# A change to a kernel

A Trainium2 kernel in Tile. Each change is traced through the code before it is run; then its result is given, and at the end why.

## The inputs

From the reference program:

~~~python
kernel_name = 'mk_conv_preact_d2_conv_nchw256_0e73cd'
~~~

The reference program's inputs, by name, type and shape:

~~~text
x: float32 [2, 256, 128, 128]
L0_conv_off_w1: float32 [18, 256, 3, 3]
L0_conv_def_w1: float32 [256, 1, 3, 3]
L0_conv_bw1: float32 [256]
L0_conv_bb1: float32 [256]
L0_conv_off_w2: float32 [18, 256, 3, 3]
L0_conv_def_w2: float32 [256, 1, 3, 3]
L0_conv_bw2: float32 [256]
L0_conv_bb2: float32 [256]
L0_conv_off_w3: float32 [18, 256, 3, 3]
L0_conv_def_w3: float32 [256, 1, 3, 3]
L0_conv_bw3: float32 [256]
L0_conv_bb3: float32 [256]
L0_conv_conv_w: float32 [256, 256, 1, 1]
L0_conv_conv_b: float32 [256]
L0_conv_n1_w: float32 [256]
L0_conv_n1_b: float32 [256]
L0_conv_n2_w: float32 [256]
L0_conv_n2_b: float32 [256]
L0_conv_mlp_w1: float32 [512, 256]
L0_conv_mlp_b1: float32 [512]
L0_conv_mlp_w2: float32 [256, 512]
L0_conv_mlp_b2: float32 [256]
L1_conv_weight: float32 [256, 256, 3, 3]
L1_conv_bias: float32 [256]
L1_conv_Wp: float32 [1]
L1_conv_Wn: float32 [1]
~~~

## The kernel

This version passes the check below. Parts that the changes do not touch are left out, as marked.

~~~python
from contextlib import ExitStack
import concourse.bass as bass
import concourse.tile as tile
from concourse import mybir
from concourse._compat import with_exitstack
from concourse.masks import make_identity
F32 = mybir.dt.float32
BF16 = mybir.dt.bfloat16
I32 = mybir.dt.int32
U32 = mybir.dt.uint32
AF = mybir.ActivationFunctionType
ALU = mybir.AluOpType
AX = mybir.AxisListType
PSUM = bass.MemoryType.PSUM
DRAM = bass.MemoryType.DRAM
P = 128
W = 128
H = 128
C = 256
KC = C // P
HID = 512
MC = HID // P
DILS = (1, 9, 12)
PAD = 12
WP = W + 2 * PAD
NTAP = 27
NOFF = 2 * NTAP
XROW = 96
NVAL = XROW + NTAP
LN_EPS = 1e-6
GN_EPS = 1e-5
THR = 13421773.0 / 2.0**28
THR_HI = 3277.0 / 2.0**16
THR_LO = THR - THR_HI
THR_HALF_ULP = 2.0**-29
REACH = 3
SR, SC = 3, 8
SA, SB = SR + 2 * REACH, SC + 2 * REACH
NSRC = SA * SB
NBLK = 17
SPX = SR * SC
SWID = NBLK * SC
SN = SR * SWID
STRIPS = range(-1, 44)
TROW, TCOL = 6, 6
TH, TW = 141, 142
PROW = 12
PH = H + 2 * PROW
FAR = 128.0
HALF = 9
YOFF = 23
YW = 176
Y1ROWS = 9
NST = 43
def _slots():
    side = lambda kx: [(b, ky, kx) for b in (2, 1) for ky in range(3)]
    near = lambda kx: [(0, ky, kx) for ky in range(3)]
    mid = [(b, ky, 1) for b in range(3) for ky in range(3)]
    return [side(0) + mid[:1], side(2), near(0) + mid[1:5], near(2) + mid[5:]]
SETS = _slots()
SLOTS = [t for s in SETS for t in s]
def natural(b, ky, kx):
    return b * 9 + kx * 3 + ky
def rows_hit(s, tap):
    b, ky, _ = tap
    y0 = SR * s - (ky - 1) * DILS[b]
    return y0 + SR > 0 and y0 < H
def cols_hit(j, tap):
    b, _, kx = tap
    x0 = SC * j - REACH - (kx - 1) * DILS[b]
    return x0 + SC > 0 and x0 < W
def runs_of(items, follows):
    out = []
    for it in items:
        if out and follows(out[-1][-1], it):
            out[-1].append(it)
        else:
            out.append([it])
    return out
@with_exitstack
def conv_preact_kernel(ctx: ExitStack, tc: tile.TileContext, t: dict, out: bass.AP):
    nc = tc.nc
    x = t["x"]
    NB = x.shape[0]
    const = ctx.enter_context(tc.tile_pool(name="const", bufs=1))
    scratch = ctx.enter_context(tc.tile_pool(name="scratch", bufs=1, space=DRAM))
    small = ctx.enter_context(tc.tile_pool(name="small", bufs=6))
    ident = const.tile([P, P], F32, name="ident")
    make_identity(nc, ident)
    mhalf = const.tile([P, 16], F32, name="mhalf")
    nc.vector.memset(mhalf, -0.5)
    def load(name, shape, src, pool=const):
        tl = pool.tile(shape, F32, name=name, tag=name, bufs=1)
        nc.sync.dma_start(tl, src)
        return tl
    def dram(ap, off, dims):
        return bass.AP(tensor=ap.tensor, offset=ap.offset + off, ap=dims)
    gmask = load("gmask", [P, P], t["gmask"])
    def stile(name, shape, dt=F32):
        return [scratch.tile(shape, dt, name=f"{name}{b}", tag=f"{name}{b}") for b in range(NB)]
    table = stile("table", [TH * TW, C])
    xplanes = stile("xplanes", [NTAP, PH * SWID])
    yplanes = stile("yplanes", [3 * NTAP, PH * SWID], BF16)
# ... lines 104 to 106 left out
    rowmax = const.tile([P, NB * H], F32, name="rowmax")
    def rsqrt(dst, var, eps):
        n = var.shape[1]
        ve = small.tile([P, n], F32, name="ve", tag="ve")
        nc.gpsimd.tensor_scalar(ve, var, eps, None, ALU.add)
        nc.gpsimd.tensor_tensor(dst, ve, mhalf[:, :n], ALU.pow)
    def group_norm(stats, name, ps):
        mv = small.tile([P, KC, 2], F32, name="gnmv", tag="gnmv", bufs=2)
        for k in range(KC):
            nc.vector.bn_aggr(mv[:, k, :], stats[:, k].rearrange("p n s -> p (n s)"))
        mean = const.tile([P, KC], F32, name=f"{name}_mean", tag=f"{name}_mean")
        rstd = const.tile([P, KC], F32, name=f"{name}_rstd", tag=f"{name}_rstd")
        pm = ps.tile([P, 512], F32, name="gnps", tag="gnps")
        nc.tensor.matmul(pm[:, 0:KC], lhsT=gmask, rhs=mv[:, :, 0], start=True, stop=True)
        nc.vector.tensor_copy(mean, pm[:, 0:KC])
        d = small.tile([P, KC], F32, name="gnd", tag="gnd", bufs=2)
        nc.vector.tensor_tensor(d, mv[:, :, 0], mean, ALU.subtract)
        nc.vector.tensor_tensor(d, d, d, ALU.mult)
        nc.vector.tensor_tensor(d, d, mv[:, :, 1], ALU.add)
        pv = ps.tile([P, 512], F32, name="gnps", tag="gnps")
        nc.tensor.matmul(pv[:, 0:KC], lhsT=gmask, rhs=d, start=True, stop=True)
        var = small.tile([P, KC], F32, name="gnvar", tag="gnvar", bufs=2)
        nc.vector.tensor_copy(var, pv[:, 0:KC])
        rsqrt(rstd, var, GN_EPS)
        return mean, rstd
    def normalise(dst, src, mean, rstd):
        nc.vector.tensor_scalar(dst, src, mean, rstd, ALU.subtract, ALU.mult)
    def margins(mg):
        zero = mg.tile([P, 14 * C], F32, name="zero")
# ... lines 136 to 138 left out
        far = mg.tile([64, run], F32, name="far")
        farb = mg.tile([64, run], BF16, name="farb")
        nc.vector.memset(far, FAR)
        nc.vector.memset(farb, FAR)
        for b in range(NB):
            tb = table[b]
            nc.gpsimd.dma_start(dram(tb, 0, [[12 * C, 71], [1, 12 * C]]), zero[0:71, 0 : 12 * C])
            nc.gpsimd.dma_start(
                dram(tb, (TROW + H) * TW * C, [[14 * C, 71], [1, 14 * C]]), zero[0:71, :]
            )
            nc.gpsimd.dma_start(
                dram(tb, TROW * TW * C, [[TW * C, H], [1, TCOL * C]]), zero[:, 0 : TCOL * C]
            )
            rest = TW - TCOL - W
            nc.gpsimd.dma_start(
                dram(tb, (TROW * TW + TCOL + W) * C, [[TW * C, H], [1, rest * C]]),
                zero[:, 0 : rest * C],
            )
            nc.gpsimd.dma_start(offd[b][H], zero[:, 0:NOFF])
            for i in range(3):
                nc.gpsimd.dma_start(dram(xplanes[b], i * 64 * run, [[run, 64], [1, run]]), far)
            for i in range(9):
                nc.gpsimd.dma_start(dram(yplanes[b], i * 64 * run, [[run, 64], [1, run]]), farb)
    def gn_input(b):
        with tc.tile_pool(name="gnload", bufs=3) as gp, tc.tile_pool(
            name="gnpsum", bufs=1, space=PSUM
        ) as ps:
            n = 8
            stats = gp.tile([P, KC, H * W // 512, 6], F32, name="stats1", tag="stats1", bufs=1)
            for g in range(H * W // 512 // n):
                for k in range(KC):
                    xt = gp.tile([P, n * 512], F32, name="xt", tag="xt")
# ... lines 171 to 176 left out
                    for j in range(n):
                        nc.vector.bn_stats(stats[:, k, g * n + j, :], xt[:, j * 512 : (j + 1) * 512])
            return group_norm(stats, f"gn1_{b}", ps)
    def offsets_phase(b, mean, rstd):
        G = 8
        NGR = H // G
        with tc.tile_pool(name="op", bufs=1) as op, tc.tile_pool(
            name="ops", bufs=2, space=PSUM
        ) as ps:
            offw = load(
# ... lines 187 to 189 left out
            xr = [op.tile([P, KC, G, WP], F32, name=f"xr{i}", tag=f"xr{i}") for i in range(3)]
            for xp in xr:
                nc.gpsimd.memset(xp[:, :, :, 0:PAD], 0.0)
                nc.gpsimd.memset(xp[:, :, :, PAD + W : WP], 0.0)
            Q = op.tile([P, H + 2 * PAD, 3 * NOFF], F32, name="Q")
            nc.gpsimd.memset(Q[:, 0:PAD, :], 0.0)
            nc.gpsimd.memset(Q[:, PAD + H :, :], 0.0)
            Qv = Q.rearrange("p r (t c n) -> p r t c n", t=3, c=2)
            tb = table[b]
            vals = [op.tile([P, G, NVAL], F32, name=f"val{i}", tag=f"val{i}") for i in range(2)]
            for v in vals:
                nc.gpsimd.memset(v, 0.0)
            def load_rows(g):
                for k in range(KC):
                    nc.sync.dma_start(
                        xr[g % 3][:, k, :, PAD : PAD + W],
                        x[b, k * P : (k + 1) * P, g * G : (g + 1) * G, :],
                    )
            def finish(g, vx, vy, half):
                rows = slice(PAD + g * G, PAD + (g + 1) * G)
                raw = op.tile([P, G, 2, NTAP], F32, name="raw", tag="raw", bufs=2)
                for br, d in enumerate(DILS):
                    n = slice(br * 9, br * 9 + 9)
                    o = raw[:, :, :, n]
                    def q(ty):
                        y0 = PAD + g * G + (ty - 1) * d
                        return Qv[:, y0 : y0 + G, ty, :, n]
                    nc.vector.tensor_tensor(o, q(0), q(1), ALU.add)
                    nc.vector.tensor_tensor(o, o, q(2), ALU.add)
# ... lines 219 to 222 left out
                am = op.tile([P, G, NOFF], F32, name="am", tag="am", bufs=1)
                nc.vector.scalar_tensor_tensor(am, flat, -1.0, flat, ALU.mult, ALU.max)
                mx = op.tile([P, G, NTAP], F32, name="mx", tag="mx", bufs=1)
                nc.vector.tensor_tensor(mx, am[:, :, 0:NTAP], am[:, :, NTAP:], ALU.max)
                nc.vector.tensor_reduce(
                    rowmax[:, b * H + g * G : b * H + (g + 1) * G], mx, AX.X, ALU.max
                )
                nc.vector.tensor_scalar(mx, mx, float(REACH), FAR, ALU.is_ge, ALU.mult)
                cl = op.tile([P, G, NOFF], F32, name="cl", tag="cl", bufs=2)
                nc.vector.tensor_scalar(cl, flat, -64.0, 64.0, ALU.max, ALU.min)
# ... lines 233 to 240 left out
                for i in range(3):
                    part = val[:, :, i * NTAP : (i + 1) * NTAP]
                    if i == 2:
                        nc.vector.tensor_copy(part, y)
                        break
                    pb = op.tile([P, G, NTAP], BF16, name="pb", tag="pb", bufs=2)
                    nc.vector.tensor_copy(pb, y)
                    nc.vector.tensor_copy(part, pb)
                    nc.vector.tensor_tensor(y, y, part, ALU.subtract)
                for r0 in range(0, G, 4):
                    vp = ps.tile([P, 512], F32, name="vp", tag="vp", bufs=1)
                    for r in range(4):
                        nc.tensor.transpose(
                            vp[0:NVAL, r * W : (r + 1) * W], val[:, r0 + r, :], ident
                        )
# ... lines 256 to 262 left out
            def write_planes(g0, vx, vy):
                y0 = g0 * G
                i = 0
                for run in runs_of(
                    SLOTS, lambda p, q: p[0] == q[0] and p[2] == q[2] and p[1] + 1 == q[1]
                ):
                    br, ky, kx = run[0]
                    d = DILS[br]
                    x0 = max(0, -REACH - (kx - 1) * d)
                    x1 = min(W, SWID - REACH - (kx - 1) * d)
                    n0 = natural(*run[0])
                    for q in range(4):
                        src, dst = (vy, yplanes[b]) if q < 3 else (vx, xplanes[b])
                        row = q % 3 * NTAP
                        off = (
                            (row + SLOTS.index(run[0])) * PH * SWID
                            + (y0 + (ky - 1) * d + PROW) * SWID
                            + x0 + (kx - 1) * d + REACH
                        )
                        (nc.sync, nc.gpsimd)[i % 2].dma_start(
                            dram(
                                dst, off,
                                [[(PH + d) * SWID, len(run)], [SWID, 2 * G], [1, x1 - x0]],
                            ),
                            src[row + n0 : row + n0 + len(run), :, x0:x1],
                        )
                        i += 1
            load_rows(0)
            vx = vy = None
            for g in range(NGR + 2):
                if g + 1 < NGR:
                    load_rows(g + 1)
                if g < NGR:
# ... lines 296 to 299 left out
                    ts = op.tile([P, G, C], F32, name="ts", tag="ts", bufs=2)
                    for r in range(G):
                        q = ps.tile([P, 512], F32, name="q", tag="q", bufs=3)
                        todo = [(k, 1, None) for k in range(KC)] + [
                            (k, kx, br) for br in range(3) for kx in (0, 2) for k in range(KC)
                        ]
                        qv = q[:, 0 : 3 * NOFF].rearrange("p (t n) -> p t n", n=NTAP)
                        for i, (k, kx, br) in enumerate(todo):
                            w = offw[:, k, kx, :]
                            o = q[:, 0 : 3 * NOFF]
                            dx = 0
                            if br is not None:
                                n = slice(br * 9, br * 9 + 9)
                                w = w.rearrange("p (t n) -> p t n", n=NTAP)[:, :, n]
                                o = qv[:, :, n]
                                dx = (kx - 1) * DILS[br]
                            nc.tensor.matmul(
                                o,
                                lhsT=xp[:, k, r, PAD + dx : PAD + dx + W],
                                rhs=w,
                                start=i == 0,
                                stop=i == len(todo) - 1,
                            )
                        nc.scalar.copy(Q[:, PAD + g * G + r, :], q[:, 0 : 3 * NOFF])
                        if r % 2 == 1:
                            tp = ps.tile([P, 512], F32, name="tp", tag="tp")
                            for j in range(2):
                                for k in range(KC):
                                    nc.tensor.transpose(
                                        tp[:, (j * KC + k) * P : (j * KC + k + 1) * P],
                                        xp[:, k, r - 1 + j, PAD : PAD + W],
# ... lines 331 to 334 left out
                            )
                    nc.scalar.dma_start(
                        dram(
                            tb, ((TROW + g * G) * TW + TCOL) * C,
                            [[C, W], [TW * C, G], [1, C]],
                        ),
                        ts,
                    )
                if g >= 2:
                    half = g % 2
                    if half == 0:
                        vx = op.tile([NTAP, 2 * G, W], F32, name="vx", tag="vx", bufs=2)
                        vy = op.tile([3 * NTAP, 2 * G, W], BF16, name="vy", tag="vy", bufs=2)
                    finish(g - 2, vx, vy, half)
                    if half == 1:
                        write_planes(g - 3, vx, vy)
    def sampling_phase(b):
        with tc.tile_pool(name="sp", bufs=1) as sp, tc.tile_pool(
            name="tents", bufs=3, space=DRAM
        ) as td, tc.tile_pool(name="sps", bufs=2, space=PSUM) as ps:
            abias = load("abias", [P, 2], t["abias"], sp)
            defw = load("defw", [P, KC, NTAP], t["defw"].rearrange("(k p) n -> p k n", p=P), sp)
            selm = load("selm", [3 * NTAP, NTAP], t["selm"], sp)
            sel = sp.tile([3 * NTAP, NTAP, NSRC], BF16, name="sel")
            nc.vector.tensor_copy(sel, selm[:, :, None].to_broadcast([3 * NTAP, NTAP, NSRC]))
            acc = [ps.tile([P, 3, 512], F32, name=f"acc{i}", tag=f"acc{i}", bufs=1) for i in range(2)]
            for a in acc:
                nc.vector.memset(a, 0.0)
            y1 = sp.tile([P, KC, YW, Y1ROWS + 2], F32, name="y1")
            nc.gpsimd.memset(y1, 0.0)
            ybr = [{}, {}, {}]
            def tents(s):
                rows = (SR * s + PROW) * SWID
                yo = sp.tile([3 * NTAP, SN], BF16, name="yo", tag="yo", bufs=3)
                nc.scalar.dma_start(yo, dram(yplanes[b], rows, [[PH * SWID, 3 * NTAP], [1, SN]]))
                tx = td.tile([SB, NTAP * SN], F32, name="tx", tag="tx")
                for s0 in range(0, NTAP, 9):
                    at = sp.tile([NSRC, SN], F32, name="at", tag="at", bufs=2)
                    nc.scalar.dma_start(
                        at,
                        dram(xplanes[b], s0 * PH * SWID + rows, [[PH * SWID, 9], [0, SB], [1, SN]]),
                    )
                    au = sp.tile([NSRC, SN], F32, name="au", tag="au", bufs=2)
                    nc.scalar.activation(
                        au.rearrange("p (x r) -> p r x", r=SR),
                        at.rearrange("p (r x) -> p r x", r=SR),
                        AF.Abs,
                        bias=abias[0:NSRC, 1:2],
                    )
                    nc.scalar.activation(au, au, AF.Relu, bias=1.0, scale=-1.0)
                    nc.scalar.dma_start(
                        dram(tx, s0 * SN, [[SN, 9], [NTAP * SN, SB], [1, SN]]), au
                    )
                return yo, tx
            def load_blocks(s):
                xb = sp.tile([NSRC, NBLK, C], F32, name="xb", tag="xb", bufs=2)
                for j in range(NBLK):
                    nc.sync.dma_start(
                        xb[:, j, :],
                        dram(
                            table[b],
                            ((SR * s - REACH + TROW) * TW + SC * j - 2 * REACH + TCOL) * C,
                            [[C, SB], [TW * C, SA], [1, C]],
                        ),
                    )
                return xb
            def load_set(taps, tt):
                v = sp.tile([NSRC, 7, SN], F32, name="v", tag="v", bufs=3)
                i = 0
                for run in runs_of([SLOTS.index(q) for q in taps], lambda p, q: p + 1 == q):
                    m = len(run)
                    nc.sync.dma_start(
                        v[:, i : i + m, :].rearrange("p t n -> p (t n)"),
                        dram(tt[1], run[0] * SN, [[NTAP * SN, SB], [0, SA], [1, m * SN]]),
                    )
                    i += m
                return v
            def spread(taps, yo):
                u = sp.tile([NSRC, 7, SN], F32, name="u", tag="u", bufs=2)
                for i, q in enumerate(taps):
                    pb = ps.tile([NSRC, 512], F32, name="pb", tag="pb", bufs=2)
                    nc.tensor.matmul(
                        pb[:, 0:SN], lhsT=sel[:, SLOTS.index(q), :], rhs=yo, start=True, stop=True
                    )
                    nc.scalar.activation(
                        u[:, i, :].rearrange("p (x r) -> p r x", r=SR),
                        pb[:, 0:SN].rearrange("p (r x) -> p r x", r=SR),
                        AF.Abs,
                        bias=abias[0:NSRC, 0:1],
                    )
                n = len(taps)
                nc.scalar.activation(u[:, 0:n, :], u[:, 0:n, :], AF.Relu, bias=1.0, scale=-1.0)
                return u
            def product(u, v, n):
                for i in range(n):
                    nc.gpsimd.tensor_tensor(v[:, i, :], u[:, i, :], v[:, i, :], ALU.mult)
            def yslice(s, tap, k, x0, n):
                br, ky, _ = tap
                y0 = SR * s - (ky - 1) * DILS[br]
                if br:
                    return ybr[br][y0 // SR][:, k, x0 : x0 + n, :]
                i = (y0 - 1) % Y1ROWS
                return y1[:, k, x0 : x0 + n, i : i + SR]
            flip = 0
            def multiply(s, taps, xb, v):
                nonlocal flip
                j0 = -1 if taps[0] in SETS[1] else 0
                order = list(range(len(taps)))
                near = [i for i in order if taps[i][0] == 0]
                rest = [i for i in order if taps[i][0] != 0]
                order = []
                while near or rest:
                    if near:
                        order.append(near.pop(0))
                    if rest:
                        order.append(rest.pop(0))
                for h in range(2):
                    for k in range(KC):
                        S = acc[flip]
                        flip ^= 1
                        for jj in range(HALF):
                            j = j0 + h * HALF + jj
                            if not 0 <= j < NBLK:
                                continue
                            hit = [i for i, q in enumerate(taps) if cols_hit(j, q)]
                            bank = S[:, jj // 3, 0 : 7 * 3 * SPX].rearrange(
                                "p (t x) -> p t x", x=3 * SPX
                            )
                            for run in runs_of(hit, lambda p, q: p + 1 == q):
                                ts = slice(run[0], run[-1] + 1)
                                nc.tensor.matmul(
                                    bank[:, ts, jj % 3 * SPX : (jj % 3 + 1) * SPX],
                                    lhsT=xb[:, j, k * P : (k + 1) * P],
                                    rhs=v[:, ts, j * SPX : (j + 1) * SPX],
                                    start=True,
                                    stop=True,
                                )
                        for i in order:
                            br, ky, kx = taps[i]
                            x0 = YOFF + (j0 + h * HALF) * SC - REACH - (kx - 1) * DILS[br]
                            sl = SLOTS.index(taps[i])
                            yv = yslice(s, taps[i], k, x0, HALF * SC).rearrange(
                                "p (g x) r -> p g x r", g=3
                            )
                            nc.vector.scalar_tensor_tensor(
                                yv,
                                S[:, :, i * 3 * SPX : (i + 1) * 3 * SPX].rearrange(
                                    "p g (x r) -> p g x r", r=SR
                                ),
                                defw[:, k, sl : sl + 1],
                                yv,
                                ALU.mult,
                                ALU.add,
                            )
            def open_rows(s):
                i = SR * s % Y1ROWS
                nc.gpsimd.memset(y1[:, :, :, i : i + SR], 0.0)
                if i == 0:
                    nc.gpsimd.memset(y1[:, :, :, Y1ROWS:], 0.0)
                for br in (1, 2):
                    D = DILS[br] // SR
                    for u in range(max(0, s - D), min(NST - 1, s + D) + 1):
                        if u not in ybr[br] and u >= s:
                            yt = sp.tile(
                                [P, KC, YW, SR], F32, name=f"yb{br}", tag=f"yb{br}", bufs=2 * D + 2
                            )
                            nc.gpsimd.memset(yt, 0.0)
                            ybr[br][u] = yt
            def close_rows(s):
                if SR * s % Y1ROWS == 0:
                    nc.vector.tensor_tensor(
                        y1[:, :, :, 0:2], y1[:, :, :, 0:2], y1[:, :, :, Y1ROWS:], ALU.add
                    )
                for br in range(3):
                    D = 1 if br == 0 else DILS[br] // SR
                    for u in range(NST):
                        if min(u + D, STRIPS[-1]) != s:
                            continue
                        if br:
                            yt = ybr[br].pop(u)[:, :, YOFF : YOFF + W, :]
                        else:
                            yt = sp.tile([P, KC, W, SR], F32, name="ys", tag="ys", bufs=1)
                            i = (SR * u - 1) % Y1ROWS
                            m = min(SR, Y1ROWS - i)
                            nc.scalar.copy(
                                yt[:, :, :, 0:m], y1[:, :, YOFF : YOFF + W, i : i + m]
                            )
                            if m < SR:
                                nc.scalar.copy(
                                    yt[:, :, :, m:], y1[:, :, YOFF : YOFF + W, 0 : SR - m]
                                )
                        nc.sync.dma_start(
                            yd[b][br].rearrange("k p n -> p k n")[
                                :, :, SR * u * W : SR * (u + 1) * W
                            ],
                            yt.rearrange("p k x r -> p k (x r)"),
                        )
            work = []
            for s in STRIPS:
                sets = [[q for q in st if rows_hit(s, q)] for st in SETS]
                sets = [st for st in sets if st]
                for i, st in enumerate(sets):
                    work.append((s, i == 0, i == len(sets) - 1, st))
            tt = {s: tents(s) for s in STRIPS[:2]}
            xb = {STRIPS[0]: load_blocks(STRIPS[0])}
            loaded = {}
            def fetch(i):
                if i < len(work):
                    s, first, _, taps = work[i]
                    if first:
                        if s + 2 in STRIPS:
                            tt[s + 2] = tents(s + 2)
                    loaded[i] = load_set(taps, tt[s])
            def prepare(i):
                if i < len(work):
                    s, _, _, taps = work[i]
                    product(spread(taps, tt[s][0]), loaded[i], len(taps))
            fetch(0)
            prepare(0)
            fetch(1)
            for i, (s, first, last, taps) in enumerate(work):
                if first:
                    open_rows(s)
                prepare(i + 1)
                fetch(i + 2)
                if first and s + 1 in STRIPS:
                    xb[s + 1] = load_blocks(s + 1)
                multiply(s, taps, xb[s], loaded.pop(i))
                if last:
                    close_rows(s)
                    del xb[s]
    def far_samples():
        flag = const.tile([P, NB * H], F32, name="flag")
        nc.gpsimd.partition_all_reduce(flag, rowmax, P, bass.bass_isa.ReduceOp.max)
        any_ = const.tile([P, 1], F32, name="any")
        nc.vector.tensor_reduce(any_, flag, AX.X, ALU.max)
        cond = const.tile([P, 1], I32, name="cond")
        nc.vector.tensor_scalar(cond, any_, float(REACH), None, ALU.is_ge)
        with tc.If(nc.values_load(cond[0:1, 0:1], min_val=0, max_val=1) > 0):
            with tc.tile_pool(name="fp", bufs=1) as fp, tc.tile_pool(
                name="fps", bufs=2, space=PSUM
            ) as ps:
                dw = load("dw", [P, NTAP, C], t["defwt"].partition_broadcast(P), fp)
                basex = load("basex", [P, NOFF], t["basex"], fp)
                for b in range(NB):
                    ybase = fp.tile([P, 1], F32, name="ybase", tag="ybase")
                    nc.vector.memset(ybase, 0.0)
                    with tc.For_i(0, NST, 1) as u:
                        ys = {}
                        for br in range(3):
                            for k in range(KC):
                                yr = fp.tile([P, W, SR], F32, name=f"yr{br}{k}", tag=f"yr{br}{k}")
                                nc.sync.dma_start(yr.rearrange("p x r -> p (x r)"), ystrip(b, br, k, u))
                                ys[br, k] = yr
                        for r in range(SR):
                            far_row(b, u, r, fp, ps, dw, basex, ybase, ys)
                        for (br, k), yr in ys.items():
                            nc.sync.dma_start(ystrip(b, br, k, u), yr.rearrange("p x r -> p (x r)"))
    def ystrip(b, br, k, u):
        v = yd[b][br, k].rearrange("p (u n) -> p u n", u=NST)
        return v[:, bass.ds(u, 1), :].rearrange("p u n -> p (u n)")
    def far_row(b, u, r, fp, ps, dw, basex, ybase, ys_):
        def tmp(name, n=NOFF, dt=F32):
            return fp.tile([P, n], dt, name=name, tag=name)
# ... lines 599 to 602 left out
        nc.sync.dma_start(raw, rows[bass.ds(u, 1), r].rearrange("u w n -> w (u n)"))
        nc.vector.scalar_tensor_tensor(gt, raw, -1.0, raw, ALU.mult, ALU.max)
        nc.vector.tensor_tensor(m[:, 0:NTAP], gt[:, 0:NTAP], gt[:, NTAP:], ALU.max)
        nc.vector.tensor_scalar(m[:, 0:NTAP], m[:, 0:NTAP], float(REACH), None, ALU.is_ge)
        nc.vector.tensor_tensor(pos, raw, basex, ALU.add)
        ys = pos[:, 0:NTAP]
        nc.vector.tensor_scalar(ys, ys, ybase, None, ALU.add)
        nc.vector.tensor_scalar(ybase, ybase, 1.0, None, ALU.add)
        nc.vector.tensor_scalar(pos, pos, -1.0, float(H), ALU.max, ALU.min)
        nc.vector.tensor_copy(ints, pos)
# ... lines 613 to 615 left out
        nc.vector.tensor_tensor(pos, pos, fl, ALU.subtract)
        nc.vector.tensor_scalar(om, pos, -1.0, 1.0, ALU.mult, ALU.add)
        xi = gt[:, 0:NTAP]
        nc.vector.tensor_scalar(xi, fl[:, NTAP:], float(TROW * TW + TCOL), None, ALU.add)
        nc.vector.scalar_tensor_tensor(xi, fl[:, 0:NTAP], float(TW), xi, ALU.mult, ALU.add)
        wt = fp.tile([P, 4, NTAP], F32, name="wt", tag="wt")
        idx = fp.tile([P, 4, NTAP], U32, name="idx", tag="idx")
        for dy, wy in ((0, om), (1, pos)):
            for dx, wx in ((0, om), (1, pos)):
                w = wt[:, 2 * dy + dx, :]
                nc.vector.tensor_tensor(w, wy[:, 0:NTAP], wx[:, NTAP:], ALU.mult)
                nc.vector.tensor_tensor(w, w, m[:, 0:NTAP], ALU.mult)
                nc.vector.tensor_scalar(
                    idx[:, 2 * dy + dx, :], xi, float(dy * TW + dx), None, ALU.add
                )
        for br in range(3):
            ya = fp.tile([P, C], F32, name="ya", tag="ya", bufs=2)
            nc.vector.memset(ya, 0.0)
            for n in range(br * 9, br * 9 + 9):
                sm = fp.tile([P, C], F32, name="sm", tag="sm", bufs=2)
                for q in range(4):
                    gq = fp.tile([P, C], F32, name="gq", tag="gq", bufs=4)
                    nc.gpsimd.indirect_dma_start(
                        out=gq,
                        out_offset=None,
                        in_=table[b],
                        in_offset=bass.IndirectOffsetOnAxis(ap=idx[:, q, n : n + 1], axis=0),
                    )
                    if q == 0:
                        nc.vector.tensor_scalar(sm, gq, wt[:, q, n : n + 1], None, ALU.mult)
                    else:
                        nc.vector.scalar_tensor_tensor(
                            sm, gq, wt[:, q, n : n + 1], sm, ALU.mult, ALU.add
                        )
                nc.vector.tensor_tensor(sm, sm, dw[:, n, :], ALU.mult)
                nc.vector.tensor_tensor(ya, ya, sm, ALU.add)
            for k in range(KC):
                tp = ps.tile([P, 512], F32, name="ftp", tag="ftp")
                nc.tensor.transpose(tp[:, 0:W], ya[:, k * P : (k + 1) * P], ident)
                yr = ys_[br, k][:, :, r]
                nc.vector.tensor_tensor(yr, yr, tp[:, 0:W], ALU.add)
    def mix_phase(b, mean, rstd, stats2, mp, ps, wts):
        R = 4
        NG = R * W
        NGRP = H // R
# ... lines 661 to 663 left out
        def load_group(g):
            px = slice(g * NG, (g + 1) * NG)
            xg = mp.tile([P, KC, NG], F32, name="xg", tag="xg", bufs=4)
            nc.sync.dma_start(xg, x[b].rearrange("(k p) h w -> p k (h w)", p=P)[:, :, px])
            q, per = divmod(g, SR)
            if per == 0:
# ... lines 670 to 672 left out
                for br in range(3):
                    yt = mp.tile([P, KC, 4, W, SR], F32, name=f"yl{br}", tag=f"yl{br}", bufs=2)
# ... lines 675 to 682 left out
            for br in range(3):
                yt = chunks[br]
                row = lambda r, yt=yt, y0=4 * per: yt[:, :, (y0 + r) // SR, :, (y0 + r) % SR]
                ys.append(row)
            state[g] = {"x": xg, "y": ys}
        def plain(src):
            return lambda r: src[:, :, r * W : (r + 1) * W]
        def layer_norm(src, scale, bias, func, dst, on_act):
            tin = ps.tile([P, 2, 512], F32, name="tin", tag="tin", bufs=2)
            st = small.tile([P, R, 6], F32, name="lnst", tag="lnst")
            mv = small.tile([P, R, 2], F32, name="lnmv", tag="lnmv")
            tv = tin.rearrange("p h (r c) -> p (h r) c", c=C)
            for r in range(R):
                for k in range(KC):
                    nc.tensor.transpose(
                        tv[:, r, k * P : (k + 1) * P], src(r)[:, k, :], ident
                    )
            yield
            for r in range(R):
                nc.vector.bn_stats(st[:, r, :], tv[:, r, :])
                nc.vector.bn_aggr(mv[:, r, :], st[:, r, :])
            rs = small.tile([P, R], F32, name="lnrs", tag="lnrs")
            rsqrt(rs, mv[:, :, 1], LN_EPS)
            yield
            n = mp.tile([P, R, C], F32, name="nrm", tag="nrm", bufs=3)
            nb = None
            if on_act:
                nb = small.tile([P, R], F32, name="lnnb", tag="lnnb")
                nc.vector.scalar_tensor_tensor(nb, mv[:, :, 0], -1.0, rs, ALU.mult, ALU.mult)
            for r in range(R):
                if r < R - on_act:
                    normalise(n[:, r, :], tv[:, r, :], mv[:, r, 0:1], rs[:, r : r + 1])
                else:
                    nc.scalar.activation(
                        n[:, r, :], tv[:, r, :], AF.Identity,
                        bias=nb[:, r : r + 1], scale=rs[:, r : r + 1],
                    )
            yield
            for k in range(KC):
                tp = ps.tile([P, 512], F32, name="tpb", tag="tpb", bufs=2)
                for r in range(R):
                    nc.tensor.transpose(
                        tp[:, r * W : (r + 1) * W], n[:, r, k * P : (k + 1) * P], ident
                    )
                if func is not None:
                    nc.scalar.activation(
                        dst[:, k, :], tp, func, bias=bias[:, k : k + 1], scale=scale[:, k : k + 1]
                    )
                else:
                    dst(k, tp)
                yield
        def mm(wt, src, m, nk):
            po = ps.tile([P, 512], F32, name="mm", tag="mm", bufs=2)
            for k in range(nk):
                nc.tensor.matmul(
                    po, lhsT=wt[:, k, m * P : (m + 1) * P], rhs=src[:, k, :],
                    start=k == 0, stop=k == nk - 1,
                )
            return po
        def branches(g):
            st = state[g]
            ge = mp.tile([P, 3, KC, NG], F32, name="ge", tag="ge", bufs=2)
            st["ge"] = ge
            for br in range(3):
                yield from layer_norm(
                    st["y"][br], cols["bw"][:, br * KC : (br + 1) * KC],
                    cols["bb"][:, br * KC : (br + 1) * KC], AF.Gelu, ge[:, br], 2,
                )
                if br:
                    for k in range(KC):
                        nc.gpsimd.tensor_tensor(ge[:, 0, k, :], ge[:, 0, k, :], ge[:, br, k, :], ALU.add)
        def first_sum(g):
            st = state[g]
            xn = mp.tile([P, KC, NG], F32, name="xn", tag="xn", bufs=1)
            for k in range(KC):
                normalise(xn[:, k], st["x"][:, k], mean[:, k : k + 1], rstd[:, k : k + 1])
            sm = mp.tile([P, KC, NG], F32, name="sm", tag="sm", bufs=1)
            yield
            for m in range(KC):
                po = mm(convw, xn, m, KC)
                yield
                nc.vector.scalar_tensor_tensor(
                    sm[:, m, :], po, cols["convb"][:, m : m + 1], st["ge"][:, 0, m, :],
                    ALU.add, ALU.add,
                )
                yield
            oT = mp.tile([P, KC, NG], F32, name="oT", tag="oT", bufs=2)
            yield from layer_norm(plain(sm), cols["n1w"], cols["n1b"], AF.Identity, oT, 2)
            st["oT"] = oT
        def mlp(g):
            st = state[g]
            oT = st["oT"]
            hT = mp.tile([P, MC, NG], F32, name="hT", tag="hT", bufs=1)
            for m in range(MC):
                po = mm(w1, oT, m, KC)
                nc.scalar.activation(hT[:, m, :], po, AF.Gelu, bias=cols["b1"][:, m : m + 1])
                yield
            r2 = mp.tile([P, KC, NG], F32, name="r2", tag="r2", bufs=1)
            for m in range(KC):
                po = mm(w2, hT, m, MC)
                yield
                nc.vector.scalar_tensor_tensor(
                    r2[:, m, :], po, cols["b2"][:, m : m + 1], oT[:, m, :], ALU.add, ALU.add
                )
                yield
            st["r2"] = r2
        def last(g):
# ... lines 790 to 795 left out
            x1 = mp.tile([P, KC, NG], F32, name="x1", tag="x1", bufs=2)
            def put(k, tp):
                nc.vector.scalar_tensor_tensor(
                    x1[:, k, :], tp, cols["n2w"][:, k : k + 1], xb[:, k], ALU.mult, ALU.add
                )
                nc.vector.bn_stats(stats2[:, k, g, :], x1[:, k, :])
# ... lines 802 to 820 left out
    def quantise(pool):
        wq = pool.tile([P, KC, 9, C], F32, name="wq", tag="wq", bufs=1)
        nc.sync.dma_start(wq, t["l1w"].rearrange("(k p) t o -> p k t o", p=P))
        scale = []
        for name in ("wp", "wn"):
            s = pool.tile([P, 1], F32, name=name, tag=name, bufs=1)
# ... lines 827 to 830 left out
        def col(name):
            return pool.tile([P, 1], F32, name=name, tag=name, bufs=1)
# ... lines 833 to 838 left out
        nc.gpsimd.partition_all_reduce(m, own, P, bass.bass_isa.ReduceOp.max)
        def ts(dst, a, s1, op0, s2=None, op1=None):
            nc.vector.tensor_scalar(dst, a, s1, s2, op0, *(() if op1 is None else (op1,)))
        ts(mh, m, 4097.0, ALU.mult)
# ... lines 843 to 854 left out
        for k in range(KC):
            for tap in range(9):
                w = wq[:, k, tap, :]
                up = pool.tile([P, C], F32, name="up", tag="up", bufs=1)
                ts(up, w, pr, ALU.subtract, er, ALU.is_ge)
                dn = pool.tile([P, C], F32, name="dn", tag="dn", bufs=1)
# ... lines 861 to 864 left out
    def ternary_phase(b, pool, ps, cring, wq, l1b, mean, rstd):
        R = 4
        NG = R * W
        NGRP = H // R
        xv = x1d[b].rearrange("(k p) (h w) -> p k h w", p=P, w=W)
        ov = out[b].rearrange("(k p) h w -> p k h w", p=P)
        loaded = {}
        def load_group(g):
            lo, hi = max(0, g * R - 1), min(H, g * R + R + 1)
            xl = pool.tile([P, KC, R + 2, W], F32, name="xl", tag="xl", bufs=3)
# ... lines 875 to 892 left out
        for g in range(NGRP):
# ... lines 894 to 896 left out
            for m in range(KC):
                pc = ps.tile([P, 512], F32, name="pc", tag="pc", bufs=4)
# ... lines 899 to 910 left out
                o = pool.tile([P, NG], F32, name="o", tag="o", bufs=3)
# ... lines 912 to 922 left out
    with tc.tile_pool(name="mg", bufs=1) as mg:
# ... lines 924 to 930 left out
    stats2 = [
        const.tile([P, KC, H * W // 512, 6], F32, name=f"stats2_{b}", tag=f"stats2_{b}")
        for b in range(NB)
    ]
    with tc.tile_pool(name="mp", bufs=1) as mp, tc.tile_pool(name="mps", bufs=2, space=PSUM) as ps:
# ... lines 936 to 947 left out
    with tc.tile_pool(name="cp", bufs=1) as cp, tc.tile_pool(name="cps", bufs=1, space=PSUM) as ps:
        l1b = load("l1b", [P, KC], t["l1b"], cp)
        cring = [
            cp.tile([P, KC, 6, W + 2], F32, name=f"cring{i}", tag=f"cring{i}") for i in range(3)
# ... lines 952 to 959 left out
def host_arrays(a):
    import numpy as np
    l0 = {k[len("L0_conv_") :]: v for k, v in a.items() if k.startswith("L0_conv_")}
    def per_channel(v):
        return v.reshape(-1, P).T
    def taps(v):
        return v.reshape(v.shape[:-1] + (3, 3)).swapaxes(-1, -2)
    offw = np.stack(
# ... lines 968 to 986 left out
    abias = np.zeros((P, 2), np.float32)
    abias[:, 0] = REACH - np.arange(P) % SA
    abias[:, 1] = REACH - np.arange(P) % SB
    arrays = {
# ... lines 991 to 996 left out
        "selm": np.tile(np.eye(NTAP, dtype=np.float32), (3, 1)),
# ... lines 998 to 1017 left out
def kernel(**inputs):
# ... lines 1019 to 1024 left out
    aps = {
        k[len("in_") :]: nc.dram_tensor(
# ... lines 1027 to 1030 left out
    out = nc.dram_tensor("out_x", a["x"].shape, F32, kind="ExternalOutput").ap()
# ... lines 1032 to 1036 left out
~~~

## The check

Each version is built for the chip and then run in the instruction-level simulator with its race detector on. The run must end, and the outputs must be finite and agree with the reference within bounds. A version can fail by a data race, a semaphore race, a deadlock, NaN or inf, wrong values, a read of memory that it has not written, or a refusal by the build. The simulator fills memory that was never written with NaN and refuses most reads of bytes that still belong to an earlier tile. Tile gives a tile its slot at its first write; tiles of one tag take their slots in the order in which the code first writes them, while other ready work may be reordered; a deadlock over slots is found when the kernel is built.

## Change 1, to the kernel above

~~~diff
--- before.py
+++ after.py
@@ -82,6 +82,7 @@
     nc = tc.nc
     x = t["x"]
     NB = x.shape[0]
+    ctx.enter_context(tc.manual_schedule())
     const = ctx.enter_context(tc.tile_pool(name="const", bufs=1))
     scratch = ctx.enter_context(tc.tile_pool(name="scratch", bufs=1, space=DRAM))
     small = ctx.enter_context(tc.tile_pool(name="small", bufs=6))
@@ -409,25 +410,28 @@
                     )
                     i += m
                 return v
-            def spread(taps, yo):
+            def weigh(taps, yo, v):
+                n = len(taps)
                 u = sp.tile([NSRC, 7, SN], F32, name="u", tag="u", bufs=2)
-                for i, q in enumerate(taps):
-                    pb = ps.tile([NSRC, 512], F32, name="pb", tag="pb", bufs=2)
-                    nc.tensor.matmul(
-                        pb[:, 0:SN], lhsT=sel[:, SLOTS.index(q), :], rhs=yo, start=True, stop=True
-                    )
-                    nc.scalar.activation(
-                        u[:, i, :].rearrange("p (x r) -> p r x", r=SR),
-                        pb[:, 0:SN].rearrange("p (r x) -> p r x", r=SR),
-                        AF.Abs,
-                        bias=abias[0:NSRC, 0:1],
-                    )
-                n = len(taps)
-                nc.scalar.activation(u[:, 0:n, :], u[:, 0:n, :], AF.Relu, bias=1.0, scale=-1.0)
-                return u
-            def product(u, v, n):
-                for i in range(n):
-                    nc.gpsimd.tensor_tensor(v[:, i, :], u[:, i, :], v[:, i, :], ALU.mult)
+                for part in range(4):
+                    i0, i1 = part * n // 4, (part + 1) * n // 4
+                    for i in range(i0, i1):
+                        pb = ps.tile([NSRC, 512], F32, name="pb", tag="pb", bufs=2)
+                        nc.tensor.matmul(
+                            pb[:, 0:SN], lhsT=sel[:, SLOTS.index(taps[i]), :], rhs=yo,
+                            start=True, stop=True,
+                        )
+                        nc.scalar.activation(
+                            u[:, i, :].rearrange("p (x r) -> p r x", r=SR),
+                            pb[:, 0:SN].rearrange("p (r x) -> p r x", r=SR),
+                            AF.Abs,
+                            bias=abias[0:NSRC, 0:1],
+                        )
+                        nc.scalar.activation(
+                            u[:, i, :], u[:, i, :], AF.Relu, bias=1.0, scale=-1.0
+                        )
+                        nc.gpsimd.tensor_tensor(v[:, i, :], u[:, i, :], v[:, i, :], ALU.mult)
+                    yield
             def yslice(s, tap, k, x0, n):
                 br, ky, _ = tap
                 y0 = SR * s - (ky - 1) * DILS[br]
@@ -436,7 +440,7 @@
                 i = (y0 - 1) % Y1ROWS
                 return y1[:, k, x0 : x0 + n, i : i + SR]
             flip = 0
-            def multiply(s, taps, xb, v):
+            def multiply(s, taps, xb, v, beside):
                 nonlocal flip
                 j0 = -1 if taps[0] in SETS[1] else 0
                 order = list(range(len(taps)))
@@ -450,6 +454,7 @@
                         order.append(rest.pop(0))
                 for h in range(2):
                     for k in range(KC):
+                        next(beside, None)
                         S = acc[flip]
                         flip ^= 1
                         for jj in range(HALF):
@@ -548,21 +553,25 @@
             def prepare(i):
                 if i < len(work):
                     s, _, _, taps = work[i]
-                    product(spread(taps, tt[s][0]), loaded[i], len(taps))
+                    yield from weigh(taps, tt[s][0], loaded[i])
             fetch(0)
-            prepare(0)
+            for _ in prepare(0):
+                pass
             fetch(1)
+            late = []
             for i, (s, first, last, taps) in enumerate(work):
+                fetch(i + 2)
+                while late:
+                    close_rows(late.pop())
                 if first:
                     open_rows(s)
-                prepare(i + 1)
-                fetch(i + 2)
                 if first and s + 1 in STRIPS:
                     xb[s + 1] = load_blocks(s + 1)
-                multiply(s, taps, xb[s], loaded.pop(i))
+                multiply(s, taps, xb[s], loaded.pop(i), prepare(i + 1))
                 if last:
-                    close_rows(s)
+                    late.append(s)
                     del xb[s]
+            close_rows(late.pop())
     def far_samples():
         flag = const.tile([P, NB * H], F32, name="flag")
         nc.gpsimd.partition_all_reduce(flag, rowmax, P, bass.bass_isa.ReduceOp.max)
~~~

### Trace

1. The diff, hunk by hunk.
- Hunk 1 enters `tc.manual_schedule()` for the whole kernel. No buffer is touched; the freedom to reorder is what it alters.
- Hunk 2 replaces `spread` and `product` by the generator `weigh(taps, yo, v)`: four parts, each with matmuls into tag `pb` (PSUM, bufs 2), Abs and Relu into tag `u` (bufs 2), and a Pool product into `v`.
- Hunks 3 and 4 give `multiply` a `beside` argument and call `next(beside, None)` once per (h, k).
- Hunk 5 makes `prepare` a generator, moves `fetch(i + 2)` to the top of the loop, lets `multiply` drive `prepare(i + 1)`, and defers `close_rows` through `late`. Among the tags touched by the moves are `v` (3), `yo` (3), `tx` (3), `xb` (2), `at` and `au` (2), `yb1` (8), `yb2` (10), `ys` (1).

2. Does the split in `weigh` cover every tap? For n = 7 the bounds are 0, 1, 3, 5, 7. For n = 2 they are 0, 0, 1, 1, 2. Every index occurs once. `multiply` calls `next` for h in 0..1 and k in 0..1, so four times, and the generator yields four times; the fourth part's work precedes the fourth yield. The whole of set i+1 is emitted before set i+1 is multiplied. For the first set, `for _ in prepare(0): pass` drains it. Past the last set, `prepare` has no work and `next` returns None.

3. Are the operands legal and written? The matmul takes `sel` and `yo`, both BF16, into 102 or fewer partitions: SA = 9, SB = 14, NSRC = 126. SN = 3 * 136 = 408 columns, inside one 512-column bank. Relu now runs on `u[:, i, :]`, just written by Abs of the same i. The Pool product reads `u` and `v` in SBUF, not PSUM. The partition count is corrected here: the output uses 126 partitions, still within 128. PSUM holds `acc0` and `acc1` at three banks each plus two `pb`, which makes eight.

4. Does deferring `close_rows` change what it reads? Old order at a strip boundary: multiply(last of s), `close_rows(s)`, then `open_rows(s + 1)`. New order: `fetch(i + 2)`, then `while late: close_rows(late.pop())`, then `open_rows(s)`. The close still precedes the open, so y1 rows are copied before `open_rows` memsets them, and the `yb` tiles are popped before new ones are first written. The final strip is closed after the loop. That move preserves the row order.

5. Does tag `v` have room? At the top of trip i, `loaded` holds i and i+1, and `fetch(i + 2)` writes a third tile. With bufs=3 the reused slot belonged to set i-1, whose multiply was emitted in trip i-1. No later reader of that tile exists. Room for `v` suffices. `xb` also works: `xb[s + 1]` reuses the slot of s-1, whose last multiply came in the previous strip.

6. Does `tx` have room? `fetch` of the first set of s calls `tents(s + 2)`. The live ones are s, s+1 and s+2; tx of s-1 is read only by `load_set` for sets of s-1, all fetched earlier in program order. So `tx` has room.

7. Does `yo` have room? Its readers are different: the matmuls in `weigh`, which run at prepare time, not fetch time. First the set counts. For s = -1, y0 = -3 - (ky - 1) * d, and `y0 + SR > 0` needs ky = 0. Each of the four SETS contains a tap with ky = 0 (`side(0)`, `side(2)`, `near(0)`, `near(2)`). So work 0..3 belong to s = -1, and work 4 is the first of s = 0.
Writes of `yo` in order: `tt = {s: tents(s) for s in STRIPS[:2]}` gives yo(-1) and yo(0). `fetch(0)` is first for s = -1, so `tents(1)` gives yo(1). All three slots are taken.
- Trip 0: fetch(2), then multiply(0) drives prepare(1), reading yo(-1).
- Trip 1: fetch(3), then multiply(1) drives prepare(2), reading yo(-1).
- Trip 2: fetch(4). `first` is true with s = 0, and 2 is in STRIPS, so `tents(2)` first writes a fourth `yo`. It needs the slot of yo(-1). Only afterwards does multiply(2) drive prepare(3), whose taps belong to s = -1 and whose matmuls use `rhs=yo` = `tt[-1][0]`.
So the fourth tile waits for a release that depends on readers emitted after it.

8. Did the old order have this? There trip 2 ran `prepare(3)` before `fetch(4)`, so the last reader of yo(-1) preceded the write of yo(2). The swap of the two calls creates the inversion.

9. Could the later readers overtake? Under `tc.manual_schedule()` each engine issues its instructions in the written order, so nothing moves them within the PE queue. By engine queues: the load `nc.scalar.dma_start(yo, ...)` in `tents(2)` sits on the ACT queue, waiting for the PE matmuls of prepare(3). Those matmuls need `pb` slots, bufs=2, and `pb` is evacuated by ACT's Abs, which lies behind the waiting DMA. Per the Trainium skill's page on DMA, a DMA does not wait on a semaphore itself; the issuing sequencer waits before dispatch. Set 3 for s = -1 has taps with ky = 0 in `near(2) + mid[5:]`. `mid[5:]` is (1,2,1), (2,0,1), (2,1,1), (2,2,1), so two taps: (0,0,2) and (2,0,1). Two `pb` tiles may indeed be in reach of PE.

10. Does that smaller count free the cycle? The two matmuls of set 3 need two `pb` slots, last used by prepare(2), whose Abs calls are earlier on ACT. On bare queues they could therefore run. But PE also has the matmuls of multiply(2) between the parts, which write `acc` after DVE reads of set 1 or of multiply(2)'s own earlier passes, and need `v` of set 2; none of these stands behind the waiting load on ACT. So at this first boundary bare queues alone need not stick.

11. A middle strip, s = 20: all taps hit, four sets of seven. The same inversion recurs at every boundary where `s + 2` is in `STRIPS`: yo(s+2) is loaded before prepare of the fourth set of s-1. That set's seven matmuls need seven `pb` tiles with two slots; the third needs ACT's Abs of the first, which stands behind the waiting load of `yo` on ACT. PE waits for ACT and ACT waits for PE. The cycle closes even without a slot allocator that works in program order. An allocator following program order stops already in trip 2, since no `yo` slot can be freed before the later reader is placed.

12. Remaining places. `ys` with bufs=1 is copied and stored in order. `manual_schedule` also fixes the order in the mix and ternary phases, whose driver lines are left out; nothing can be concluded there. The `offsets_phase` rings reuse slots only after their readers in the printed order.

13. Weighing: arithmetic, coverage and row closing hold. The certain fault is the three-slot `yo` ring, asked for a fourth live tile before the last readers of the oldest, with reordering switched off. The forecast is a deadlock over slots, most likely reported at build in the sampling phase.

Verdict before the run: it deadlocks (chance of passing: 4 in 100).

### Result

The version deadlocked.

~~~text
DeadlockException: Deadlock detected!
Tile yo_8149 (needed by I-8150, InstDMACopy from kernel.py::370) is waiting for a slot of tag 'yo' (without tag= or offset=, a tile's tag is its name) of pool 'sp' (bufs=3); all of that tag's slots are held by yo_7582, yo_7621, yo_7812.
Tile v_8262 (needed by I-8263, InstDMACopy from kernel.py::407) is waiting for a slot of tag 'v' (without tag= or offset=, a tile's tag is its name) of pool 'sp' (bufs=3); all of that tag's slots are held by v_7961, v_8062, v_8170.
Tile pb_8217 (needed by I-8218, InstMatmult from kernel.py::420) is waiting for a slot of tag 'pb' (without tag= or offset=, a tile's tag is its name) of pool 'sps' (bufs=2); all of that tag's slots are held by pb_8175, pb_8196.
If the tiles on a line above must be live at the same time, raise bufs= for their tag or give some of them another tag.
  line 1041, in kernel: with tile.TileContext(nc) as tc:
~~~

## Trying a fix

Steps 7, 9 and 11 found it. At set 8's fetch, `yo_8149` is yo(3); yo(0), yo(1), yo(2) fill bufs=3. Set 7 still reads yo(0), but `pb_8217` needs an Abs queued behind that load. `v_8262` follows. Loading `yo` one strip ahead restores order without more space.

~~~diff
--- before.py
+++ after.py
@@ -365,8 +365,11 @@
             nc.gpsimd.memset(y1, 0.0)
             ybr = [{}, {}, {}]
-            def tents(s):
+            def load_yo(s):
                 rows = (SR * s + PROW) * SWID
                 yo = sp.tile([3 * NTAP, SN], BF16, name="yo", tag="yo", bufs=3)
                 nc.scalar.dma_start(yo, dram(yplanes[b], rows, [[PH * SWID, 3 * NTAP], [1, SN]]))
+                return yo
+            def tents(s):
+                rows = (SR * s + PROW) * SWID
                 tx = td.tile([SB, NTAP * SN], F32, name="tx", tag="tx")
                 for s0 in range(0, NTAP, 9):
@@ -387,5 +390,5 @@
                         dram(tx, s0 * SN, [[SN, 9], [NTAP * SN, SB], [1, SN]]), au
                     )
-                return yo, tx
+                return tx
             def load_blocks(s):
                 xb = sp.tile([NSRC, NBLK, C], F32, name="xb", tag="xb", bufs=2)
@@ -407,5 +410,5 @@
                     nc.sync.dma_start(
                         v[:, i : i + m, :].rearrange("p t n -> p (t n)"),
-                        dram(tt[1], run[0] * SN, [[NTAP * SN, SB], [0, SA], [1, m * SN]]),
+                        dram(tt, run[0] * SN, [[NTAP * SN, SB], [0, SA], [1, m * SN]]),
                     )
                     i += m
@@ -542,4 +545,5 @@
                     work.append((s, i == 0, i == len(sets) - 1, st))
             tt = {s: tents(s) for s in STRIPS[:2]}
+            yos = {STRIPS[0]: load_yo(STRIPS[0])}
             xb = {STRIPS[0]: load_blocks(STRIPS[0])}
             loaded = {}
@@ -550,9 +554,11 @@
                         if s + 2 in STRIPS:
                             tt[s + 2] = tents(s + 2)
+                        if s + 1 in STRIPS:
+                            yos[s + 1] = load_yo(s + 1)
                     loaded[i] = load_set(taps, tt[s])
             def prepare(i):
                 if i < len(work):
                     s, _, _, taps = work[i]
-                    yield from weigh(taps, tt[s][0], loaded[i])
+                    yield from weigh(taps, yos[s], loaded[i])
             fetch(0)
             for _ in prepare(0):
~~~

When the first set of s is fetched, yo(s + 1) reuses the slot of s - 2, all of whose matmuls are already emitted; s - 1, s and s + 1 fill the three slots. Each strip is still loaded before its first `weigh`, and SBUF use is unchanged. The `v`, `u` and `xb` rings also reuse slots only after earlier readers. The remaining risk is a hidden fault in a later phase with left-out driver lines under `tc.manual_schedule()`. Chance of passing: 85 in 100.

The patched version passed the check.

The pass confirms that loading `yo` one strip ahead removes the cycle; the patched version was not run on a chip. It cures the fault and keeps the early `fetch`, the interleaved `weigh` and the late close. It gives up one strip of `yo` prefetch distance; `tx` is still built two ahead. The other place is `bufs=` of tag `yo`: a fourth slot would keep that distance and take more SBUF.

## Why change 1 failed

The rule, from the message and the code: a tile waits until a slot of its tag is released, so every reader that must release it has to be able to run without an engine queued behind the waiting write. Here that order is kept under `tc.manual_schedule()`. Before the change, `prepare(i + 1)` stood before `fetch(i + 2)`, so the oldest `yo` had its last reader written before the new load.

On a chip. The build stops while the instructions are being ordered, so no program exists and nothing reaches a chip.

The trace in hindsight. The forecast of a deadlock was right. Step 7 found the inversion and step 11 closed the cycle through `pb` and ACT. Step 11 is false where it says an allocator in program order "stops already in trip 2": by the ids, strip 2's `yo` got its slot there. Set 3 has two taps and `pb` two slots, so its matmuls need no Abs behind the load, as step 10 says; step 9 is false for that set where it makes them depend on an Abs behind the waiting DMA. The stop came in trip 6, whose next set has five taps, split 1, 1, 1, 2. Step 3's "102 or fewer" is 126, corrected in the same step. Step 11's "four sets of seven" is also false: `side(2)` has six taps, so a full strip has sets of 7, 6, 7 and 7; the fourth set, on which the argument rests, does have seven. What step 12 left open in the mix and ternary phases is settled for the check by the patched version, which keeps `tc.manual_schedule()` and passed.

To carry over. When a prefetch is moved ahead of a stage that still reads the oldest tile of its ring, under a fixed written order, recount the ring from the last reader. Then follow, at each boundary, whether that reader needs an engine queued behind the prefetch; here it first does where the tap count exceeds the PSUM slots.
